# A change to a kernel

A Trainium2 kernel in raw Bass. Each change is traced through the code before it is run; then its result is given, and at the end why.

## The inputs

The reference program's inputs, by name, type and shape:

~~~text
x: float32 [3125, 256]
src: int32 [50000]
dst: int32 [50000]
edge_weight: float32 [50000]
L0_gnn_weight1: float32 [64, 256]
L0_gnn_weight2: float32 [64, 256]
L0_gnn_gamma: float32 [256]
L0_gnn_beta: float32 [256]
L0_ffn_W_gat: float32 [256, 16]
L0_ffn_att_src: float32 [4, 4]
L0_ffn_att_dst: float32 [4, 4]
L0_ffn_b_gat: float32 [16]
L0_ffn_ln_gamma: float32 [16]
L0_ffn_ln_beta: float32 [16]
L0_ffn_W1: float32 [4, 256, 512]
L0_ffn_b1: float32 [4, 512]
L0_ffn_W2: float32 [4, 512, 256]
L0_ffn_b2: float32 [4, 256]
L0_ffn_edge_index: int32 [2, 32768]
L1_gnn_W_qkv: float32 [256, 768]
L1_gnn_b_qkv: float32 [768]
L1_gnn_W_out: float32 [256, 256]
L1_gnn_b_out: float32 [256]
L1_ffn_gate_w: float32 [256, 16]
L1_ffn_gate_b: float32 [16]
L1_ffn_w1: float32 [16, 256, 512]
L1_ffn_b1: float32 [16, 512]
L1_ffn_w2: float32 [16, 512, 256]
L1_ffn_b2: float32 [16, 256]
L1_ffn_gamma: float32 [256]
L1_ffn_beta: float32 [256]
~~~

## The kernel

This version passes the check below. Parts that the changes do not touch are left out, as marked.

~~~python
from contextlib import ExitStack
import concourse.bass as bass
from concourse import mybir
F32 = mybir.dt.float32
BF16 = mybir.dt.bfloat16
I32 = mybir.dt.int32
F16 = mybir.dt.float16
ALU = mybir.AluOpType
ACT = mybir.ActivationFunctionType
AX = mybir.AxisListType.X
P = 128
N = 3125
D = 256
NT = -(-N // P)
# ... lines 15 to 32 left out
GI = 16
NGI = NI // GI
IU = 112
NU = 4 * IU
NGU = NU // GI
UP = 8
PW = P + 2
NTAB = 4
KZ = 4
VR = 8
JS, CT, CB = 12, 2, 6
# ... lines 44 to 53 left out
class Count:
# ... lines 55 to 65 left out
    def at(self, i, per):
# ... lines 67 to 79 left out
def row(tile, t):
    return tile[:, bass.ds(t, 1), :].rearrange("p a d -> p (a d)")
def table_rows(tab):
    return tab.rearrange("(t p) f -> p t f", p=P)
def kernel_body(nc, x, src, dst, edge_weight, g0_w1, g0_w2, g0_gamma, g0_beta, f0_wgat,
# ... lines 85 to 112 left out
    def hold(eng, sem, value):
        if isinstance(value, int):
            eng.wait_ge(sem, value)
        else:
            name = str(eng.engine)
            if name not in ticks:
                ticks[name] = top.enter_context(nc.semaphore("tick_" + name.split(".")[-1]))
            eng.wait_ge(sem, value)
            eng.sem_inc(ticks[name], 1)
    with top:
        weights_in, blank = top.enter_context(nc.semaphore("weights_in")), top.enter_context(nc.semaphore("blank"))
        X = keep_sb(top, "X", [P, NT, D])
        ident = keep_sb(top, "ident", [P, P])
        ones = keep_sb(top, "ones", [P, P])
        iota_free = keep_sb(top, "iota_free", [P, P])
        iota_part = keep_sb(top, "iota_part", [P, 1])
# ... lines 129 to 164 left out
        def items_phase(srcI, dlI, wI, tile_row, key_rows, nbrU, dlN, tile_u, goal_rows, zeros, XN, xn_table):
            ctx, sb, ps, sem = phase()
            with ctx:
                W = 3
# ... lines 169 to 201 left out
                with nc.Block() as block:
# ... lines 203 to 224 left out
                    def _(sp):
# ... lines 226 to 238 left out
                        for n in range(2):
                            at = n * (NU * P + 1)
# ... lines 241 to 384 left out
        def norm_phase(table=None, rows_keep=None, cols_keep=None, project=None, q_keep=None, fetch=None):
            ctx, sb, ps, sem = phase()
            with ctx:
# ... lines 388 to 400 left out
                if project:
                    w_dram, PN, bias, sink = project
# ... lines 403 to 542 left out
        def sort_start_phase(key_dram, pay_dram, key, lo, hi, carried):
            E, T, J, W = E2, NJ2, J2, 2
# ... lines 545 to 624 left out
        def gnn0_phase(srcI, dlI, wI, tile_row, key_rows, XN, tile_u, goal_rows, H, gam, bet,
                       keyC, lo, hi, carried, first, endrow, none_row, firstrow, pay_out):
            ctx, sb, ps, sem = phase()
            with ctx:
# ... lines 629 to 633 left out
                hot = sb("hot", [P, 2, GI, P])
                of_units = lambda t: t.rearrange("p s i e -> p (s i e)")[:, 0:NGU * PW].rearrange("p (g w) -> p g w", w=PW)
                wide, pens = of_units(kb[:, :, :, :]), of_units(same[:, :, :, :])
                T = NJ2
                onelo, onehi = sb("onelo", [P, 2, JS, P], BF16), sb("onehi", [P, 2, JS, NH], BF16)
                lowT = sb("lowT", [P, 2, JS, P], BF16)
                keyB, lowB = sb("keyB", [P, 2, JS, P], F16), sb("lowB", [P, 2, JS, P], F16)
# ... lines 641 to 665 left out
                added = [sem(f"added{k}") for k in range(NTAB)]
# ... lines 667 to 672 left out
                with nc.Block() as block:
                    @block.sync
                    def _(sp):
                        def keys(m, s, z):
                            at = bass.ds(m * GI + z * (GI // KZ), GI // KZ)
# ... lines 678 to 727 left out
                    def _(dve):
# ... lines 729 to 789 left out
                        def pairs(b, s):
# ... lines 791 to 796 left out
                            for u in range(GI):
                                at = bass.ds(m * GI + u, 1)
# ... lines 799 to 1020 left out
        def sorted_keys(block, sb, ps, sem, first, key_out, keep, pen, cont, src, lows_made):
            T = NJ2
# ... lines 1023 to 1032 left out
            iotas, chain, hots, gridded, totals, summed, stepped, shifted = (
# ... lines 1034 to 1086 left out
        def gnn0_dense(H, gam, bet, first, key_out, keep, pen, cont, src, XNT, w_dram, PN, sink):
            ctx, sb, ps, sem = phase()
            with ctx:
                parts = sb("parts", [P, 2, NTAB, GT, D])
                HW = GT * P // 2
# ... lines 1092 to 1103 left out
                chain, added, turned, columns, mm1, ev1, counted = (sem(n) for n in ("chain", "added", "turned", "columns", "mm1", "ev1", "counted"))
# ... lines 1105 to 1109 left out
                with nc.Block() as block:
# ... lines 1111 to 1127 left out
                    def _(dve):
# ... lines 1129 to 1139 left out
                        def count_columns(g):
                            for m in range(2):
                                dve.wait_ge(ev1, 2 * g + m + 1)
                                for hf in range(2):
                                    at = g * GT * P + hf * HW
# ... lines 1145 to 1300 left out
        LBN, LSL = 4, 4
# ... lines 1302 to 1305 left out
        def gat_phase(HG, XNT, b1T, cont, endrow, G):
            H, F, W = 4, 16, 24
            A0 = W - F
            NL = NT * F
            C, CW = F // H, W + 1
            OB = -(-NT // 2)
            ctx, sb, ps, sem = phase()
            with ctx:
# ... lines 1314 to 1320 left out
                lowB, hotL = sb("lowB", [P, LSL, LBN, P], F16), sb("hotL", [P, 2, LBN, P])
# ... lines 1322 to 1326 left out
                M, AE = sb("M", [P, H, NJ2 + 1]), sb("AE", [P, 2, H, NJ2])
# ... lines 1328 to 1337 left out
                args, exps, states, stored, chain = (sem(n) for n in ("args", "exps", "states", "stored", "chain"))
                self_score, agg, SC = sb("self_score", [P, NT, H]), sb("agg", [P, NT, F]), sb("SC", [P, NT, E0])
                own, other = sb("own", [P, NT, W]), sb("other", [P, NT, CW])
                diag, eqm, tmp = sb("diag", [P, H + 1, P]), sb("eqm", [P, P]), sb("tmp", [P, P])
# ... lines 1342 to 1353 left out
                with nc.Block() as block:
# ... lines 1355 to 1378 left out
                    def _(dve):
# ... lines 1380 to 1387 left out
                        def one_hots(k):
                            dve.wait_ge(lowB_in[k % LSL], 16 * (k // LSL + 1))
                            if k >= 2:
                                dve.wait_ge(looked, LBN * (k - 1))
                                dve.wait_ge(weighed, LBN * (k - 1))
                            c.inc(v.tensor_tensor(hotH[:, k % 2, :, :], iota_free[:, 0:NT].unsqueeze(1).broadcast_to([P, LBN, NT]),
                                                  highf[:, NG2 + k * LBN:NG2 + (k + 1) * LBN].unsqueeze(2).broadcast_to([P, LBN, NT]), ALU.is_equal))
                            c.inc(v.tensor_scalar(hotL[:, k % 2, :, :], lowB[:, k % LSL, :, :], iota_part[:, 0:1], None, ALU.is_equal))
                            c.wait()
                            dve.sem_inc(onehots, 1)
# ... lines 1398 to 1519 left out
                        A = agg[:, :, :]
# ... lines 1521 to 1554 left out
                    def _(pe):
# ... lines 1556 to 1598 left out
                        def take_others():
                            pe.wait_ge(targ, 1)
                            pe.wait_ge(rows_tw, 1)
                            for t in range(NT):
                                at = t % OB * CW
# ... lines 1604 to 1618 left out
                    def _(act):
                        def gelu(n):
                            if n >= 2:
                                act.wait_ge(rows_out, (n - 1) * GT)
                            for f in range(FC0):
                                act.wait_ge(hidden, n * FC0 + f + 1)
                                a.activation(hT[:, n % 2, f, :].rearrange("p (a c) -> p a c", a=2), psH[f % 2][:, :, 0:HN], ACT.Gelu,
                                             bias=b1T[:, n // NG * FC0 + f:n // NG * FC0 + f + 1]).then_inc(acted, 1)
                        act.wait_ge(b1_turned, 1)
                        a.copy(b1T[:, :], psL[:, 0, 0:E0 * FC0]).then_inc(b1_out, 1)
                        act.wait_ge(b1_out, 1)
                        gelu(0)
                        for n in range(STEPS):
# ... lines 1632 to 1638 left out
                            for t in range(GT):
                                act.wait_ge(rows_out, n * GT + t + 1)
                                a.copy(Ye[:, n % 2, t, :], psY[:, (n * GT + t) % 2, 0:D]).then_inc(rows_read, 1)
                            if n == STATES_AT:
                                act.wait_ge(args, 1)
                                flat = AE[:, :, :, :].rearrange("p n h j -> p (n h j)")
                                a.activation(flat, flat, ACT.Exp).then_inc(exps, 1)
# ... lines 1646 to 1650 left out
                        a.activation(var[:, :], var[:, :], ACT.Sqrt, bias=eps_col[:, :], scale=1.0 / F).then_inc(rooted, 1)
# ... lines 1652 to 1696 left out
        def add_experts_phase(G, table, w_dram, bias, kv, Qs, dlN):
            ctx, sb, ps, sem = phase()
            with ctx:
                PN, KN = 3 * D, 2 * D
# ... lines 1701 to 1720 left out
                with nc.Block() as block:
                    @block.sync
                    def _(sp):
# ... lines 1724 to 1732 left out
                        sp.dma_start(bb[:, :], bias.partition_broadcast(P)).then_inc(w_in, 16)
# ... lines 1734 to 1808 left out
                    def _(pe):
# ... lines 1810 to 1813 left out
                        def turn_rows(g):
                            for t in tiles(g):
# ... lines 1816 to 1821 left out
                                nc.tensor.transpose(psT[:, t % 2, P:D], xn[:, g % 2, t % GT, P:D], ident[:, :]).then_inc(turned, 1)
# ... lines 1823 to 1856 left out
                    def _(act):
                        def lay_shift(g):
                            for t in tiles(g):
# ... lines 1860 to 1862 left out
                                a.copy(shift[:, g % 3, t % GT, :], psA[:, t % 2, 0:D]).then_inc(shifted, 1)
                        def root(g):
                            act.wait_ge(stats, (g + 1) * GT)
                            a.activation(sd[:, group(g)], mv[:, group(g), 1], ACT.Sqrt, bias=eps_col[:, :]).then_inc(rooted, 1)
                        def lay_rows(g):
                            for t in tiles(g):
# ... lines 1869 to 1871 left out
                                a.copy(xt[:, g % 2, :, t % GT * P:(t % GT + 1) * P], psT[:, t % 2, 0:D].rearrange("p (k c) -> p k c", k=2)).then_inc(columns, 1)
                        for b in range(GB):
                            act.wait_ge(gates_t, b + 1)
                            t1 = min(4 * b + 4, NT)
                            a.copy(gT[:, 4 * b:t1, :].rearrange("e t p -> e (t p)"), psA[0:E0, b % 2, 0:(t1 - 4 * b) * P]).then_inc(gates_s, 1)
# ... lines 1877 to 1886 left out
        def gate_phase(SC, E, G, chosen=None, weight=None):
# ... lines 1888 to 1926 left out
        MAX_BLOCKS = (2 * N + E3 * (P - 1)) // P
# ... lines 1928 to 1930 left out
        def dispatch_phase(chosen, token_of, place_of, block_expert, b1T):
            E, KB = E3, MAX_BLOCKS
            HB = 2 * GT
            ctx, sb, ps, sem = phase()
            with ctx:
# ... lines 1936 to 1945 left out
                chain, marked, summed, hots, joined = (sem(n) for n in ("chain", "marked", "summed", "hots", "joined"))
# ... lines 1947 to 1950 left out
                with nc.Block() as block:
# ... lines 1952 to 1955 left out
                    def _(act):
                        act.wait_ge(b1_turned, 1)
                        a.copy(b1T[:, :], psB[:, 0:E * FC3]).then_inc(b1_out, 1)
                    @block.tensor
                    def _(pe):
                        pe.wait_ge(marked, 1)
                        nc.tensor.matmul(psTot[:, 0:E * NT], ones[:, :], flat(both[:, :, :]), start=True, stop=True)
                        nc.tensor.matmul(psI[:, 0:E * NT], upper[:, :], flat(both[:, :, :]), start=True, stop=True).then_inc(summed, 1)
                        pe.wait_ge(b1_in, 16)
                        nc.tensor.transpose(psB[:, 0:E * FC3], b1r[:, :], ident[0:E * FC3, 0:E * FC3]).then_inc(b1_turned, 1)
                        for g in range(NG):
                            pe.wait_ge(hots, g + 1)
# ... lines 1968 to 1972 left out
                    def _(dve):
# ... lines 1974 to 2010 left out
                        for g in range(NG):
                            if g >= 2:
                                dve.wait_ge(joined, g - 1)
                            at = slice(g * HB, (g + 1) * HB)
# ... lines 2015 to 2018 left out
                            dve.sem_inc(hots, 1)
# ... lines 2020 to 2030 left out
        def sparse_experts_phase(block_expert, token_of, place_of, W1r, W2r, b1T):
            KB, S = MAX_BLOCKS, SLOTS
            PASSES = KB // S
            ctx, sb, ps, sem = phase()
            with ctx:
# ... lines 2036 to 2048 left out
                with nc.Block() as block:
                    @block.gpsimd
                    def _(pool):
                        def gather(k):
                            pool.indirect_dma_start(out=xb[:, k % S, :], out_offset=None, in_=xn_tab,
                                                    in_offset=bass.IndirectOffsetOnAxis(ap=token_of[:, k:k + 1], axis=0)).then_inc(x_in[k % S], 16)
# ... lines 2055 to 2070 left out
                    def _(pe):
                        def turn(k, s, i):
# ... lines 2073 to 2075 left out
                            nc.tensor.transpose(psX[:, s % 2, P:D], xb[:, s, P:D], ident[:, :]).then_inc(turned, 1)
# ... lines 2077 to 2124 left out
                    def _(dve):
                        def first_weights(k, s):
                            e = dve.value_load(block_expert[0:1, bass.ds(k, 1)], min_val=0, max_val=E3 - 1)
                            after(dve, hidden, k - 1)
                            v.tensor_copy(w1c[:, s % 2, :, :], W1r[:, :, bass.ds(e, 1), :].rearrange("p c a f -> p c (a f)")).then_inc(w1_copied, 1)
# ... lines 2130 to 2143 left out
                        def body(i):
                            for s in range(S):
# ... lines 2146 to 2153 left out
                                v.tensor_tensor(yb[:, s, :], psY[:, s % 2, 0:D], b2s[:, bass.ds(e, 1), :].rearrange("p a d -> p (a d)"), ALU.add).then_inc(rows_read, 1)
                        loop(dve, PASSES - 1, body)
                        body(PASSES - 1)
        def combine_phase(weight):
            ctx, sb, ps, sem = phase()
            with ctx:
# ... lines 2160 to 2169 left out
                with nc.Block() as block:
# ... lines 2171 to 2190 left out
                    def _(dve):
# ... lines 2192 to 2207 left out
                        def scale(g):
# ... lines 2209 to 2228 left out
                    def _(act):
                        for g in range(NG):
                            act.wait_ge(stats, (g + 1) * GT)
                            a.activation(sd[:, group(g)], mv[:, group(g), 1], ACT.Sqrt, bias=eps_col[:, :]).then_inc(rooted, 1)
                            act.wait_ge(offset, g + 1)
                            for t in tiles(g):
                                a.activation(Y[:, t, :], Y[:, t, :], ACT.Identity, bias=back[:, t:t + 1], scale=rs[:, t:t + 1]).then_inc(normed, 1)
        def attention_phase(nbrU, dlN, tile_u, Qs, acc):
# ... lines 2237 to 2239 left out
            QU = 4
            HP, RING, LAG = GI // QU, 2 * GI // QU, 5
            TRIPS = NGU // 2
            AW = H * C1
            ctx, sb, ps, sem = phase()
            with ctx:
                KV = sb("KV", [P, 2, GI, 2 * D])
                hot, hotT = sb("hot", [P, RING * QU, P]), sb("hotT", [P, 2, QU * P])
                away, awayT, lowB = sb("away", [P, QU, P]), sb("awayT", [P, QU * P]), sb("lowB", [P, 2, HP, QU * P], F16)
# ... lines 2249 to 2251 left out
                F, R, M, A, E = (sb(n, [P, P]) for n in ("F", "R", "M", "A", "E"))
                low, high = sb("low", [1, H, GI + 1]), sb("high", [1, H, GI + 1])
                Cf, Cb, turned, colS = sb("Cf", [1, H, GI + 1]), sb("Cb", [1, H, GI + 1]), sb("turned", [1, 2, GI, H]), sb("colS", [P, 2])
                fac, diag, star, facS = sb("fac", [H, 1]), sb("diag", [H, H]), sb("star", [H, 2, P]), sb("facS", [P, H])
                msg = sb("msg", [P, 2, QU, H, C1])
                iS = sb("iS", [P, 2, GI], I32)
                den = sb("den", [P, NT * H])
                psQ, psO, psM = ps("psQ", [P, 2, QU * D]), ps("psO", [P, 2, 512]), ps("psM", [P, 512])
                kv_in, pen_in = [sem(f"kv_in{k}") for k in range(RING)], [sem(f"pen_in{k}") for k in range(2)]
                staged, chain, squared, hots, evac, expanded, q_read, scored = (
                    sem(n) for n in ("staged", "chain", "squared", "hots", "evac", "expanded", "q_read", "scored"))
                rows_s, ends, rowed, carried, cols_s, args, fac_out, exps, backs, exd = (
                    sem(n) for n in ("rows_s", "ends", "rowed", "carried", "cols_s", "args", "fac_out", "exps", "backs", "exd"))
                weighed, dens, outs, added, rescaled = (sem(n) for n in ("weighed", "dens", "outs", "added", "rescaled"))
                starred = sem("starred")
                def began(b, off):
                    return not isinstance(b, int) or RING * b + off >= 0
                def later(n, least):
                    return not isinstance(n, int) or n >= least
                with nc.Block() as block:
                    @block.gpsimd
                    def _(pool):
                        def body(b):
                            for s in range(2):
                                if not zero(b):
                                    hold(pool, weighed, RING * (b - 1) + HP * s + 1)
                                nc.gpsimd.tensor_copy(iS[:, s, :], nbrU[:, bass.ds((2 * b + s) * GI, GI)]).then_inc(staged, 1)
                                hold(pool, staged, 2 * b + s + 1)
                                for j in range(HP):
# ... lines 2281 to 2286 left out
                                    for u in range(QU * j, QU * j + QU):
                                        if not zero(b) and u % QU == 2:
                                            hold(pool, q_read, q - 1)
                                        pool.indirect_dma_start(out=KV[:, s, u, :], out_offset=None, in_=kv_tab,
                                                                in_offset=bass.IndirectOffsetOnAxis(ap=iS[:, s, u:u + 1], axis=0)).then_inc(kv_in[k], 16)
                        loop(pool, TRIPS, body)
                    @block.sync
                    def _(sp):
                        def lows(g, s):
                            sp.dma_start(lowB[:, s, :, :].rearrange("p j e -> p (j e)"), low_tab[bass.ds(g * GI * P, GI * P)].partition_broadcast(P)).then_inc(low_in[s], 16)
                        for s in range(2):
                            lows(s, s)
                        def body(b):
                            for s in range(2):
# ... lines 2301 to 2304 left out
                                sp.dma_start(pen[:, s, :], pen_tab[bass.ds(g, 1), :, :].rearrange("a p w -> p (a w)")).then_inc(pen_in[s], 16)
                                sp.dma_start(gate[:, s, :, :, :].rearrange("p n h i -> p (n h i)"), gate_tab[bass.ds(g, 1), :]).then_inc(pen_in[s], 16)
# ... lines 2307 to 2312 left out
                    def _(dve):
# ... lines 2314 to 2317 left out
                        c.inc(v.memset(acc[:, :, :], 0.0))
                        c.wait()
                        def products(b, k):
                            s, u, q = k // HP, k % HP * QU, RING * b + k
                            hold(dve, kv_in[k], 16 * QU * (b + 1))
                            hold(dve, expanded, q + 1)
                            v.tensor_tensor(KV[:, s, u:u + QU, 0:D], KV[:, s, u:u + QU, 0:D], psQ[:, k % 2, :].rearrange("p (x d) -> p x d", d=D),
                                            ALU.mult).then_inc(q_read, 1)
                        def scores(b, k):
                            s, u, q = k // HP, k % HP * QU, RING * b + k
                            hold(dve, q_read, q + 1)
                            v.tensor_reduce(S[:, s, u:u + QU, :], KV[:, s, u:u + QU, 0:D].rearrange("p x (h c) -> p x h c", c=DH), AX, ALU.add).then_inc(scored, 1)
                        def unit_ends(b, k):
                            g, o = 2 * b + k // HP, 1 - k // HP
                            hold(dve, pen_in[o], 32 * (b if o else b + 1))
                            hold(dve, rows_s, g)
                            v.tensor_tensor_scan(F[:, :], pen[:, o, 0:P], psM[:, 0:P], -BIG, ALU.add, ALU.max).then_inc(ends, 1)
                            v.tensor_tensor_scan(R[:, ::-1], pen[:, o, 1:P + 1][:, ::-1], psM[:, 0:P][:, ::-1], -BIG, ALU.add, ALU.max).then_inc(ends, 1)
                        def across(b, k, links):
                            g, o = 2 * b + k // HP, 1 - k // HP
                            row_of = lambda j: psM[0:1, j * P:(j + 1) * P].rearrange("p (i h) -> p h i", h=H)
# ... lines 2339 to 2347 left out
                            if "turns" in links:
                                hold(dve, chain, c.base + c.n)
                                v.tensor_copy(turned[:, 0, :, :].rearrange("p i h -> p h i"), Cf[:, :, 0:GI]).then_inc(carried, 1)
                                v.tensor_copy(turned[:, 1, :, :].rearrange("p i h -> p h i"), Cb[:, :, 1:GI + 1]).then_inc(carried, 1)
                        def maxima(b, k):
                            g, o = 2 * b + k // HP, 1 - k // HP
                            hold(dve, cols_s, g)
                            c.inc(v.tensor_copy(colS[:, :], psM[:, 3 * P:3 * P + 2]))
                            hold(dve, chain, c.base + c.n)
                            c.inc(v.tensor_tensor_scan(F[:, :], pen[:, o, 0:P], psM[:, 0:P], colS[:, 0:1], ALU.add, ALU.max))
                            c.inc(v.tensor_tensor_scan(R[:, ::-1], pen[:, o, 1:P + 1][:, ::-1], psM[:, 0:P][:, ::-1], colS[:, 1:2], ALU.add, ALU.max))
                            hold(dve, chain, c.base + c.n)
                            c.inc(v.tensor_tensor(M[:, :], F[:, :], R[:, :], ALU.max))
# ... lines 2361 to 2370 stand in the diff
                            else:
                                hold(dve, exd, g + 1)
# ... lines 2373 to 2392 stand in the diff
                        def step(b, k, new=True):
# ... lines 2394 to 2424 stand in the diff
                                step(b, k)
                            if c.n < PER:
                                dve.sem_inc(chain, PER - c.n)
                                c.n = PER
                        loop(dve, TRIPS, body)
                        c.end(TRIPS)
                        for k in range(LAG + 1):
                            step(TRIPS, k, False)
                        dve.wait_ge(added, NU // 2)
                        heads = acc[:, :, :].rearrange("p t (h c) -> p (t h) c", c=C1)
                        c.seq(v.tensor_scalar(den[:, :], heads[:, :, DH], 1e-30, None, ALU.max))
                        c.seq(v.reciprocal(den[:, :], den[:, :]))
                        c.seq(v.tensor_tensor(heads[:, :, 0:DH], heads[:, :, 0:DH], den[:, :].unsqueeze(2).broadcast_to([P, NT * H, DH]), ALU.mult))
                    @block.tensor
                    def _(pe):
                        def expand(b, k):
                            q = RING * b + k + 1
                            hold(pe, evac, q + 1)
                            if later(q, 2):
                                hold(pe, q_read, q - 1)
                            for x in range(QU):
                                if x % 2 == 0:
                                    t = pe.value_load(tile_u[0:1, bass.ds(QU * q + x, 1)], min_val=0, max_val=NT - 1)
                                ins = nc.tensor.matmul(psQ[:, (k + 1) % 2, x * D:(x + 1) * D], hotT[:, (k + 1) % 2, x * P:(x + 1) * P],
                                                       Qs[:, bass.ds(t, 1), :].rearrange("p a d -> p (a d)"), start=True, stop=True)
                            ins.then_inc(expanded, 1)
                        def out(b, k):
                            q, slot = RING * b + k - LAG - 1, (k - LAG - 1) % RING
# ... lines 2453 to 2465 stand in the diff
                            if past and j == 0:
                                hold(pe, scored, RING * b + k)
                                if later(g, 2):
                                    hold(pe, exd, g - 1)
# ... lines 2470 to 2486 stand in the diff
                                    ins = nc.tensor.matmul(psM[:, 3 * P + n:3 * P + n + 1], turned[0:1, n, :, :].rearrange("p i h -> p (i h)"), ones[0:1, 0:1],
                                                           start=True, stop=True)
                                ins.then_inc(cols_s, 1)
                        expand(0, -1)
                        def body(b):
                            for k in range(RING):
                                step(b, k)
                        loop(pe, TRIPS, body)
                        for k in range(LAG + 1):
# ... lines 2496 to 2520 stand in the diff
                            a.activation(star[:, 1, :], iota_free[0:H, :], ACT.Square, bias=pen[0:H, o, PW - 1:PW]).then_inc(starred, 1)
                            hold(act, starred, 2 * (2 * b + k // HP) - 1)
                            a.activation(star[:, 0, :], star[:, 1, :], ACT.Relu, bias=ones[0:H, 0:1], scale=-1.0).then_inc(starred, 1)
                            hold(act, starred, 2 * (2 * b + k // HP))
                            a.activation(star[:, 1, :], star[:, 0, :], ACT.Identity, bias=ones[0:H, 0:1], scale=-1.0)
                        def exponents(b, k):
                            g = 2 * b + k // HP
                            hold(act, args, 2 * g)
                            a.activation(E[:, :], A[:, :], ACT.Exp, scale=SCALE)
                            a.activation(fac[:, :], fac[:, :], ACT.Exp, scale=SCALE).then_inc(fac_out, 1)
                            hold(act, fac_out, g)
                            a.mul(diag[:, :], ident[0:H, 0:H], fac[:, 0:1]).then_inc(exps, 1)
                        def lay_exponents(b, k):
                            g, o = 2 * b + k // HP, 1 - k // HP
                            hold(act, backs, g)
                            if later(g, 2):
                                hold(act, rescaled, g - 1)
                            if later(g, 3):
                                hold(act, weighed, HP * (g - 2))
                            a.copy(facS[:, :], psM[:, 3 * P + 4:3 * P + 4 + H])
                            a.copy(ex[:, o, :, :].rearrange("p i h -> p (i h)"), psM[:, P:2 * P]).then_inc(exd, 1)
                        def sums(b, k):
                            q, slot = RING * b + k - LAG, (k - LAG) % RING
                            s, u = slot // HP, slot % HP * QU
                            hold(act, exd, 2 * b + (k - LAG) // HP + 1)
                            if later(q, 2):
                                hold(act, outs, 2 * (q - 1))
# ... lines 2548 to 2554 stand in the diff
                                sums(b, k)
                            if past and j == 0:
                                cut_node(b, k)
                            if past and j == 1:
                                exponents(b, k)
# ... lines 2560 to 2571 stand in the diff
            ctx, sb, ps, sem = phase()
            with ctx:
                XNR = sb("XNR", [P, NT, D])
                wo, bo = sb("wo", [P, 2, D]), sb("bo", [P, D])
                u, ut = sb("u", [P, GT, D]), sb("ut", [P, 2, GT, P])
                psT, psO = ps("psT", [P, 2, 512]), ps("psO", [P, 2, 512])
                w_in, summed, turned, columns, done, added, chain = (sem(n) for n in ("w_in", "summed", "turned", "columns", "done", "added", "chain"))
                with nc.Block() as block:
                    @block.sync
                    def _(sp):
                        sp.dma_start(wo[:, :, :], g1_wout.rearrange("(k p) n -> p k n", p=P)).then_inc(w_in, 16)
                        sp.dma_start(bo[:, :], g1_bout.partition_broadcast(P)).then_inc(w_in, 16)
                        sp.dma_start(XNR[:, :, :], table_rows(xn_tab)).then_inc(w_in, 16)
                    @block.vector
                    def _(dve):
                        dve.wait_ge(w_in, 48)
                        def body(g):
                            if not zero(g):
                                hold(dve, turned, g * GT)
                            for s in range(GT):
                                t = g * GT + s
                                v.tensor_tensor(u[:, s, :].rearrange("p (c h) -> p c h", h=H), row(agg, t).rearrange("p (h c) -> p c h", h=H)[:, 0:DH, :],
                                                row(XNR, t).rearrange("p (c h) -> p c h", h=H), ALU.add).then_inc(summed, 1)
                            for s in range(GT):
                                t = g * GT + s
                                v.tensor_tensor(row(X, t), row(X, t), bo[:, :], ALU.add).then_inc(chain, 1)
                            for s in range(GT):
# ... lines 2599 to 2601 left out
                                v.tensor_tensor(row(X, t), row(X, t), psO[:, s % 2, 0:D], ALU.add).then_inc(added, 1)
                        loop(dve, NG, body)
                    @block.tensor
                    def _(pe):
                        pe.wait_ge(w_in, 48)
                        def body(g):
                            for s in range(GT):
# ... lines 2609 to 2611 left out
                                nc.tensor.transpose(psT[:, s % 2, 0:P], u[:, s, 0:P], ident[:, :])
                                nc.tensor.transpose(psT[:, s % 2, P:D], u[:, s, P:D], ident[:, :]).then_inc(turned, 1)
                            for s in range(GT):
                                hold(pe, columns, g * GT + s + 1)
                                if not zero(g) or s >= 2:
                                    hold(pe, added, g * GT + max(s - 1, 0))
                                for k in range(2):
                                    ins = nc.tensor.matmul(psO[:, s % 2, 0:D], ut[:, k, s, :], wo[:, k, :], start=(k == 0), stop=(k == 1))
# ... lines 2620 to 2622 left out
                    def _(act):
                        def body(g):
                            for s in range(GT):
# ... lines 2626 to 2628 left out
                                a.copy(ut[:, :, s, :], psT[:, s % 2, 0:D].rearrange("p (k c) -> p k c", k=2)).then_inc(columns, 1)
# ... lines 2630 to 2632 left out
        with i_ctx:
            nbrU = keep_sb(i_ctx, "nbrU", [P, NU], I32)
            dlN = keep_sb(i_ctx, "dlN", [P, NU + UP])
            tile_u = keep_sb(i_ctx, "tile_u", [P, NU + UP], I32)
# ... lines 2637 to 2700 left out
def kernel(**inputs):
# ... lines 2702 to 2707 left out
    for name in _INS:
        arr = _np.ascontiguousarray(inputs[name])
        arrays[f"in_{name}_dram"] = arr
        args.append(nc.dram_tensor(f"in_{name}_dram", arr.shape, _mybir.dt.from_np(arr.dtype), kind="ExternalInput").ap())
# ... lines 2712 to 2715 left out
~~~

## The check

Each version is built for the chip and then run in the instruction-level simulator with its race detector on. The run must end, and the outputs must be finite and agree with the reference within bounds. A version can fail by a data race, a semaphore race, a deadlock, NaN or inf, wrong values, a read of memory that it has not written, or a refusal by the build. The simulator fills memory that was never written with NaN and refuses most reads of bytes that still belong to an earlier tile.

## Change 1, to the kernel above

~~~diff
--- before.py
+++ after.py
@@ -2361,10 +2361,7 @@
                             hold(dve, chain, c.base + c.n)
                             v.tensor_scalar(fac[:, :], colS[0:H, 0:1], M[0:H, 0:1], 0.0, ALU.subtract, ALU.min).then_inc(args, 1)
                             v.tensor_tensor(A[:, :], psM[:, 0:P], M[:, :], ALU.subtract).then_inc(args, 1)
-                        def tiles_of(b, k):
-                            q = RING * b + k - LAG - 1
-                            return [dve.value_load(tile_u[0:1, bass.ds(QU * q + 2 * x, 1)], min_val=0, max_val=NT - 1) for x in range(2)]
-                        def regroup(b, k, t):
+                        def regroup(b, k):
                             g = 2 * b + (k - LAG - 1) // HP
                             if not later(g, 1):
                                 dve.sem_inc(rescaled, 1)
@@ -2373,20 +2370,16 @@
                                 n = 2 * (RING * b + k - LAG - 1)
                                 if later(n, 1):
                                     hold(dve, added, n)
+                                t = dve.value_load(tile_u[0:1, bass.ds(2 * n, 1)], min_val=0, max_val=NT - 1)
                                 tile = acc[:, bass.ds(t, 1), :].rearrange("p a (h c) -> p (a h) c", h=H)
                                 v.tensor_tensor(tile, tile, facS[:, :].unsqueeze(2).broadcast_to([P, H, C1]), ALU.mult).then_inc(rescaled, 1)
-                        def add(b, k, x, t):
-                            n = 2 * (RING * b + k - LAG - 1) + x
-                            hold(dve, outs, n + 1)
-                            if later(n, 1):
-                                hold(dve, added, n)
-                            if x == 0 and (k - LAG - 1) % HP == 0:
-                                hold(dve, rescaled, 2 * b + (k - LAG - 1) // HP + 1)
-                            v.tensor_tensor(row(acc, t), row(acc, t), psO[:, x, 0:AW], ALU.add).then_inc(added, 1)
                         def weigh(b, k):
                             slot = (k - LAG) % RING
                             s, u = slot // HP, slot % HP * QU
+                            q = RING * b + k - LAG
                             hold(dve, exd, 2 * b + (k - LAG) // HP + 1)
+                            if later(q, 2):
+                                hold(dve, outs, 2 * (q - 1))
                             v.tensor_tensor(msg[:, k % 2, :, :, 0:DH], KV[:, s, u:u + QU, D:2 * D].rearrange("p x (h c) -> p x h c", c=DH),
                                             ex[:, s, u:u + QU, :].unsqueeze(3).broadcast_to([P, QU, H, DH]), ALU.mult).then_inc(weighed, 1)
                         PER = 2 * (5 + 4)
@@ -2394,31 +2387,23 @@
                             j, past = k % HP, began(b, k - HP) and (new or k < HP)
                             summing = began(b, k - LAG - 1)
                             weighing = began(b, k - LAG) and (new or k < LAG)
-                            if summing:
-                                t = tiles_of(b, k)
                             if past and j == 1:
                                 maxima(b, k)
                             if new:
                                 products(b, k)
                             if past and j == 0:
                                 unit_ends(b, k)
-                            if summing and (k - LAG - 1) % HP == 0:
-                                regroup(b, k, t[0])
                             if new:
                                 scores(b, k)
+                            if summing and (k - LAG - 1) % HP == 0:
+                                regroup(b, k)
                             if past and j == 0:
                                 across(b, k, ["rows"])
-                            if summing:
-                                add(b, k, 0, t[0])
                             if past and j == 0:
                                 across(b, k, ["scans"])
-                                if summing:
-                                    add(b, k, 1, t[1])
                                 across(b, k, ["turns"])
                             if weighing:
                                 weigh(b, k)
-                            if summing and not (past and j == 0):
-                                add(b, k, 1, t[1])
                         def body(b):
                             c.at(b, PER)
                             for k in range(RING):
@@ -2453,13 +2438,19 @@
                             hold(pe, hots, q + 1)
                             hold(pe, weighed, q + 1)
                             hold(pe, dens, q + 1)
-                            for x in range(QU):
-                                if x % 2 == 0 and later(q, 1):
-                                    hold(pe, added, 2 * (q - 1) + x // 2 + 1)
-                                ins = nc.tensor.matmul(psO[:, x // 2, 0:AW], hot[:, QU * slot + x, :], msg[:, (k - 1) % 2, x, :, :].rearrange("p h c -> p (h c)"),
-                                                       start=(x % 2 == 0), stop=(x % 2 == 1))
-                                if x % 2:
-                                    ins.then_inc(outs, 1)
+                            for x in range(2):
+                                n = 2 * q + x
+                                t = pe.value_load(tile_u[0:1, bass.ds(2 * n, 1)], min_val=0, max_val=NT - 1)
+                                if later(q, 1):
+                                    hold(pe, added, n - 1)
+                                for u in range(2):
+                                    nc.tensor.matmul(psO[:, x, 0:AW], hot[:, QU * slot + 2 * x + u, :], msg[:, (k - 1) % 2, 2 * x + u, :, :].rearrange("p h c -> p (h c)"),
+                                                     start=(u == 0), stop=False)
+                                if x == 0 and (k - LAG - 1) % HP == 0:
+                                    hold(pe, rescaled, 2 * b + (k - LAG - 1) // HP + 1)
+                                if later(n, 1):
+                                    hold(pe, added, n)
+                                nc.tensor.matmul(psO[:, x, 0:AW], ident[:, :], row(acc, t), start=False, stop=True).then_inc(outs, 1)
                         def step(b, k, new=True):
                             j, past = k % HP, began(b, k - HP) and (new or k < HP)
                             g, o = 2 * b + k // HP, 1 - k // HP
@@ -2470,17 +2461,17 @@
                                 nc.tensor.transpose(psM[:, 0:P], S[:, o, :, :].rearrange("p i h -> p (i h)"), ident[:, :]).then_inc(rows_s, 1)
                             if new:
                                 expand(b, k)
+                            if past and j == 1:
+                                hold(pe, exps, g)
+                                nc.tensor.matmul(psM[:, 3 * P + 4:3 * P + 4 + H], star[:, 1, :], ident[0:H, 0:H], start=True, stop=False)
+                                nc.tensor.matmul(psM[:, 3 * P + 4:3 * P + 4 + H], star[:, 0, :], diag[:, :], start=False, stop=True)
+                                nc.tensor.transpose(psM[:, P:2 * P], E[:, :], ident[:, :]).then_inc(backs, 1)
                             if began(b, k - LAG - 1):
                                 out(b, k)
                             if past and j == 0:
                                 hold(pe, ends, 2 * g)
                                 nc.tensor.matmul(psM[0:1, P:2 * P], F[:, P - 1:P], ident[:, :], start=True, stop=True)
                                 nc.tensor.matmul(psM[0:1, 2 * P:3 * P], R[:, 0:1], ident[:, :], start=True, stop=True).then_inc(rowed, 1)
-                            if past and j == 1:
-                                hold(pe, exps, g)
-                                nc.tensor.matmul(psM[:, 3 * P + 4:3 * P + 4 + H], star[:, 1, :], ident[0:H, 0:H], start=True, stop=False)
-                                nc.tensor.matmul(psM[:, 3 * P + 4:3 * P + 4 + H], star[:, 0, :], diag[:, :], start=False, stop=True)
-                                nc.tensor.transpose(psM[:, P:2 * P], E[:, :], ident[:, :]).then_inc(backs, 1)
                             if past and j == 0:
                                 hold(pe, carried, 2 * g)
                                 for n in range(2):
@@ -2496,25 +2487,32 @@
                             step(TRIPS, k, False)
                     @block.scalar
                     def _(act):
-                        def one_hots(b, k):
-                            n, at = RING * b + k + 1, (k + 1) % RING * QU
-                            slot, nth = (k + 1) // HP % 2, (n // RING if isinstance(n, int) else b + (k + 1) // RING) + 1
+                        def square_turned(n, slot, i, nth):
                             hold(act, low_in[slot], 16 * nth)
                             if later(n, 1):
                                 hold(act, evac, n)
-                            a.activation(awayT[:, :], lowB[:, slot, (k + 1) % HP, :], ACT.Square, bias=iota_part[:, 0:1]).then_inc(squared, 1)
-                            if later(n, 1):
-                                hold(act, hots, n)
+                            a.activation(awayT[:, :], lowB[:, slot, i, :], ACT.Square, bias=iota_part[:, 0:1]).then_inc(squared, 1)
+                        def one_hots(b, k):
+                            m, at = RING * b + k + 1, (k + 1) % RING * QU
+                            n, past = m + 1, 1 + (QU + 1) * m
+                            square_turned(n, (k + 2) // HP % 2, (k + 2) % HP, (n // RING if isinstance(n, int) else b + (k + 2) // RING) + 1)
+                            if later(m, 1):
+                                hold(act, hots, m)
                             for x in range(QU):
-                                a.activation(away[:, x, :], iota_free[:, :], ACT.Square, bias=dlN[:, bass.ds(QU * n + x, 1)]).then_inc(squared, 1)
-                            hold(act, squared, (QU + 1) * n + 1)
+                                a.activation(away[:, x, :], iota_free[:, :], ACT.Square, bias=dlN[:, bass.ds(QU * m + x, 1)]).then_inc(squared, 1)
+                            hold(act, squared, past + 1)
                             if later(n, 2):
                                 hold(act, expanded, n - 1)
-                            a.activation(hotT[:, (k + 1) % 2, :], awayT[:, :], ACT.Relu, bias=ones[:, 0:1], scale=-1.0).then_inc(evac, 1)
-                            if later(n, RING):
-                                hold(act, outs, 2 * (n - RING) + 2)
-                            hold(act, squared, (QU + 1) * (n + 1))
+                            a.activation(hotT[:, (k + 2) % 2, :], awayT[:, :], ACT.Relu, bias=ones[:, 0:1], scale=-1.0).then_inc(evac, 1)
+                            if later(m, RING):
+                                hold(act, outs, 2 * (m - RING) + 2)
+                            hold(act, squared, past + QU + 1)
                             a.activation(hot[:, at:at + QU, :], away[:, :, :], ACT.Relu, bias=ones[:, 0:1], scale=-1.0).then_inc(hots, 1)
+                        def add(b, k, x):
+                            n = 2 * (RING * b + k - LAG - 1) + x
+                            t = act.value_load(tile_u[0:1, bass.ds(2 * n, 1)], min_val=0, max_val=NT - 1)
+                            hold(act, outs, n + 1)
+                            a.copy(row(acc, t), psO[:, x, 0:AW]).then_inc(added, 1)
                         def cut_node(b, k):
                             o = 1 - k // HP
                             hold(act, pen_in[o], 32 * (b if o else b + 1))
@@ -2548,7 +2546,7 @@
                             a.copy(msg[:, k % 2, :, :, DH], ex[:, s, u:u + QU, :]).then_inc(dens, 1)
                         def step(b, k, new=True):
                             j, past = k % HP, began(b, k - HP) and (new or k < HP)
-                            summing = began(b, k - LAG)
+                            summing = began(b, k - LAG) and (new or k < LAG)
                             if new:
                                 one_hots(b, k)
                             if summing and j != 1:
@@ -2560,12 +2558,18 @@
                                 lay_exponents(b, k)
                             if summing and j == 1:
                                 sums(b, k)
+                            if began(b, k - LAG - 1):
+                                for x in range(2):
+                                    add(b, k, x)
+                        square_turned(0, 0, 0, 1)
+                        act.wait_ge(squared, 1)
+                        a.activation(hotT[:, 0, :], awayT[:, :], ACT.Relu, bias=ones[:, 0:1], scale=-1.0).then_inc(evac, 1)
                         one_hots(0, -1)
                         def body(b):
                             for k in range(RING):
                                 step(b, k)
                         loop(act, TRIPS, body)
-                        for k in range(LAG):
+                        for k in range(LAG + 1):
                             step(TRIPS, k, False)
         def out_phase(agg):
             H, DH = 8, 32
~~~

### Trace

1. The diff, hunk by hunk.
   - DVE: `tiles_of` and `add` go. `regroup` loads its own `t` (`tile_u`, index `2 * n`).
   - DVE: `weigh` gains a wait on `outs`. In `step`, `regroup` moves behind `scores`.
   - PE `out`: per x, two hot matmuls into `psO[:, x]`, then `ident` times `row(acc, t)`, with waits on `added` and `rescaled`.
   - PE `step`: the `backs` block (psM, `star`, `diag`, `E`) moves ahead of `out`.
   - ACT: `square_turned` is split off, so `awayT`/`hotT` are made one index earlier. `add` is now a copy from `psO` to `acc`.
   - ACT: `summing` is narrowed, a prologue is added, and the tail is `LAG + 1` steps.

2. Constants: QU=4, HP=4, RING=8, LAG=5, TRIPS=28/2=14, hence q runs 0..111 and n runs 0..223. Old tile index `QU*q + 2*x`; new `2*n = 4q + 2x`: equal. The largest is 446, inside NU+UP=456.

3. Are the operands of the third matmul legal? `ident` and `acc` are SBUF, contraction 128, output AW columns, as the hot matmuls already write. The start flags are True, False, False with stop on the last. psO is `[P, 2, 512]`, one 2 KiB bank per x, as the Trainium skill's PSUM page sizes a bank. No other start=True enters the bank in between, so its accumulation rule gives hot sums plus acc. Act then copies the total to the same row, where DVE used to add. The arithmetic matches, and acc starts from `memset 0.0`, so no 0 times NaN arises.

4. Does PE read `acc` before the memset? First out: b=0, k=6, q=0, and (k-6)%4=0, so it holds `rescaled` 1. That comes from `dve.sem_inc(rescaled, 1)` for g=0, after `c.inc(memset)`, `c.wait()`. Ordered by `hold(pe, rescaled, ...)`.

5. Bank reuse of psO. At q=10: x=0, n=20, holds `added` 19, meaning the copy of n=18 (same bank) is done. x=1, n=21, holds 20, meaning n=19 is done. At q=0 nothing earlier exists. Before the ident matmul it holds `added` n, so every earlier acc store is visible, a same-tile one included. Act holds `outs` n+1 before reading. PE and ACT never hold one bank together.

6. Does `regroup` collide with the new acc users? It holds `added` 2q, so all copies, and through them all PE reads, for smaller n are finished. PE holds `rescaled` g+1 before reading the tile at x=0. Act's copy comes after `outs`, later still. facS: ACT's `lay_exponents` for g holds `rescaled` g-1; at k=5 that is 2b, raised at k=2 by the regroup of group 2b-1. No overwrite is open.

7. The removed DVE `add` carried the `outs` wait which protected msg. New weigh: q=8b+k-5 writes `msg[:, k % 2]`; its former reader is out of q-2, which ends with outs = 2(q-1). The added `hold(dve, outs, 2 * (q - 1))` is exactly that; q=0 and 1 have no former reader. ACT's `sums` already has its own. Closed.

8. Does PE's x=1 wait on act inside one step loop back? PE step k needs `added` 2q+1, from act's `add(b, k, 0)` at the end of act step k. Act's earlier waits there: `expanded` n-1 = 8b+k+1 (PE expand of step k-1), `outs` 2(m-8)+2 with m-8=8b+k-7 (out of step k-1), `sums` outs for q-2 (step k-1). All lie behind PE. At j=0, `cut_node` waits on pen_in and its own `starred`.

9. j=1: `exponents` needs args 2g, from maxima at the head of DVE step k, needing cols_s of PE's j=0 end. `lay_exponents` needs `backs`, and act's add follows it; with `backs` behind `out`, x=1 would wait for ever. The hunk moves `backs` ahead of `out`, and its `exps` wait needs nothing of that `out`. The cycle is absent.

10. j=2 (k=2, 6): PE waits for DVE's regroup of the same step. DVE ahead of it: products needs `expanded` 8b+k+1 (PE step k-1), scores, then `exd` g+1 (k=6: 2b+1, laid at act k=5) and `added` 2q (act step k-1). No loop. j=0: DVE's across chain needs PE's `rowed` behind out; out needs weighed q+1 from DVE step k-1 and act's copy, neither behind across. DVE's weigh at step k waits on out of step k-1. Free.

11. psM with `backs` earlier: PE writes it after `exps` g, itself after args 2g, when DVE's last psM read `A` has completed. Act reads after `backs`; the next write at j=0 holds exd g-1. No bank conflict.

12. The one-hot counts. Prologue: squared 1, evac 1 (index 0, hotT slot 0). `one_hots(0,-1)`: m=0, n=1, past=1; turned square gives 2, four more give 6; waits 2 and 6 match, evac becomes 2. At m=10: squared before is 51, waits 52 and 56: 51+1 and 51+5. hotT slot `(k+2)%2` is the parity of n; expand reads `(k+1)%2` for index n-1: consistent. It waits `expanded` n-1, index n-2 consumed. awayT is held by `evac` n.

13. Last trip, b=13: k=6 gives n=112, k=7 gives n=113: slot 0, i=0 and 1, nth 15. The old code at k=7 already used n=112, slot 0, nth 15, so that load exists and carries the whole group. Index 113 goes to hotT slot 1, which expand (last q=112, slot 0) never reads. Units 452..455 lie within UP. Where low_tab's padding is written is left out.

14. SP's reload wait for lowB is left out. If it counts `evac`, `hots` or `squared`, the awayT square of index n now comes no later in any of these counts (5n-3 against 5n+1), so an old threshold remains sufficient. It is also met before the data are needed: slot 0 for the next round is wanted at k=6, its last read is at k=1.

15. Tail: act k=0..5 adds q=106..111; sums stops at k<5; PE out k=0..5; regroup only at k=2, q=108, g=27. Total `added` 224 = NU//2, matching the closing wait. PER counts only chain, untouched.

16. The riskiest access is PE's read of `row(acc, t)` between act's copies and DVE's regroup; `hold(pe, added, n)` with the `rescaled` wait closes it. The likeliest deadlock is met by moving `backs`. What remains is the padding group and hidden SP lines, with no printed fault. The forecast is a pass.

Verdict before the run: it passes the check (chance of passing: 82 in 100).

### Result

The version passed the check. It also gave the right result on a Trainium2 chip.

## Why change 1 passed

A near version deadlocked:

~~~text
DeadlockException: Deadlock detected!
simulate(): machine quiescent with 5 timeline(s) still parked — deadlock:
  Core 0: ACT waits for PE, PE waits for ACT.
  The program has branches, so an instruction said to be still to come may never run.
  Core 0: ACT is stuck at I-14321 (EventSemaphore, just after kernel.py:2530): backs_9 (Sem130) is 1 and must be >= 2. PE I-12870 (Matmult, kernel.py:2474) would add 1, but comes 6 instructions after I-12858, where PE is stuck; 2 more instructions would add to it.
[cut]
~~~

From that version to this one:

~~~diff
--- before.py
+++ after.py
@@ -2462,4 +2462,9 @@
                             if new:
                                 expand(b, k)
+                            if past and j == 1:
+                                hold(pe, exps, g)
+                                nc.tensor.matmul(psM[:, 3 * P + 4:3 * P + 4 + H], star[:, 1, :], ident[0:H, 0:H], start=True, stop=False)
+                                nc.tensor.matmul(psM[:, 3 * P + 4:3 * P + 4 + H], star[:, 0, :], diag[:, :], start=False, stop=True)
+                                nc.tensor.transpose(psM[:, P:2 * P], E[:, :], ident[:, :]).then_inc(backs, 1)
                             if began(b, k - LAG - 1):
                                 out(b, k)
@@ -2468,9 +2473,4 @@
                                 nc.tensor.matmul(psM[0:1, P:2 * P], F[:, P - 1:P], ident[:, :], start=True, stop=True)
                                 nc.tensor.matmul(psM[0:1, 2 * P:3 * P], R[:, 0:1], ident[:, :], start=True, stop=True).then_inc(rowed, 1)
-                            if past and j == 1:
-                                hold(pe, exps, g)
-                                nc.tensor.matmul(psM[:, 3 * P + 4:3 * P + 4 + H], star[:, 1, :], ident[0:H, 0:H], start=True, stop=False)
-                                nc.tensor.matmul(psM[:, 3 * P + 4:3 * P + 4 + H], star[:, 0, :], diag[:, :], start=False, stop=True)
-                                nc.tensor.transpose(psM[:, P:2 * P], E[:, :], ident[:, :]).then_inc(backs, 1)
                             if past and j == 0:
                                 hold(pe, carried, 2 * g)
~~~

The weakest place is the new in-step exchange between PE and ACT. `out` needs `hold(pe, added, n)` for x=1, and ACT's own `add(b, k, 0)` supplies that count at the end of the same step. At j=1 ACT first passes `lay_exponents`, which holds `backs` g. PE must therefore raise `backs` before `out`, and it does: the block ending in `.then_inc(backs, 1)` now stands between `expand(b, k)` and `out(b, k)`. Its own wait, `exps` g, needs nothing of that `out`.

The near version differs only in having that block behind `out`. At b=0, k=5 (g=1) `began` is false for `out`, so `backs` reached 1. At b=1, k=1, g=2 and q=3. ACT parks on `backs` >= 2, which is the message. PE is stuck at I-12858, before the Matmult I-12870 that would raise it. Likely this is the `added` 7 hold for n=7, since the copy of n=6 is queued behind ACT's park; the printed part of the message does not name the semaphore that PE waits on.

The deciding rule comes from the code and the message: each queue stops at an unmet wait, so no increment may stand behind a wait that needs it.

The trace in hindsight. Step 9 decided it: it names the cycle that the near run shows ("with `backs` behind `out`, x=1 would wait for ever") and the move that removes it. Recounted: `added` ends at 224 = NU//2, squared waits at m=10 are 52 and 56, and the last turned index is 113 in hotT slot 1. Step 13 (padding of low_tab) and step 14 (SP's reload wait) rested on left-out lines; the passing run settles both for the simulator, and the chip's right result is separate evidence.

To carry over. When an engine's work inside a step comes to depend on another engine's later work in that same step, list every wait ahead of that later work and check that its increment is issued before the new wait. Begin with the first trip in which both blocks run.
